# A change to a kernel

A Trainium2 kernel in raw Bass. Each change is traced through the code before it is run; then its result is given, and at the end why.

## The inputs

The reference program's inputs, by name, type and shape:

~~~text
L0_attn_x: float32 [4, 1024, 128]
L0_attn_ema_out: float32 [128]
L0_attn_logit_decay: float32 []
L0_attn_log_tau: float32 []
L0_attn_log_blend: float32 []
L0_attn_logit_blend_seq: float32 []
L0_ffn_router_W: float32 [128, 8]
L0_ffn_router_b: float32 [8]
L0_ffn_W1: float32 [8, 128, 512]
L0_ffn_b1: float32 [8, 512]
L0_ffn_W2: float32 [8, 512, 128]
L0_ffn_b2: float32 [8, 128]
L0_c: float32 [4, 128]
L0_wmod: float32 [128, 768]
~~~

## The kernel

This version passes the check below.

~~~python
import concourse.bass as bass
from concourse import mybir
from contextlib import ExitStack
f32, bf16, i32 = mybir.dt.float32, mybir.dt.bfloat16, mybir.dt.int32
ALU = mybir.AluOpType
ACT = mybir.ActivationFunctionType
AX = mybir.AxisListType
B, T, D = 4, 1024, 128
P = 128
NT = T // P
E, F = 8, 512
FC = F // P
TOKENS = B * T
TILES = (TOKENS + E * (P - 1)) // P
REGION = TOKENS + P
DUMMY = TILES - TOKENS // P
H2, X1, GG, TOK = 0, D, 2 * D, 3 * D
ROW = 3 * D + 4
LN_EPS = 1e-5
GELU_A = 0.044715
GELU_C = 0.7978845608028654
MASKED = -4.0
SLOTS = 6
SA, CA, GA, SB, CB, GB = range(6)
def wait_for(eng, sem, value):
    if not (isinstance(value, int) and value <= 0):
        eng.wait_ge(sem, value)
def build(nc, x_d, ema_d, decay_d, tau_d, blend_d, seq_d, rw_d, rb_d, w1_d, b1_d, w2_d, b2_d, c_d, wmod_d, out_d):
    ctx = ExitStack()
    with ctx:
        def sb(name, shape, dt=f32):
            return ctx.enter_context(nc.sbuf_tensor(name, shape, dt))
        def sem(name):
            return ctx.enter_context(nc.semaphore(name))
        rows_d = nc.dram_tensor("expert_rows", [E * REGION + DUMMY * P, ROW], f32, kind="Internal").ap()
        out_rows = out_d.rearrange("b t d -> (b t) d")
        ident = sb("ident", [P, P])
        ident_h = sb("ident_h", [P, P], bf16)
        mask_h = sb("mask_h", [P, P], bf16)
        before_h = sb("before_h", [P, P], bf16)
        ones_h = sb("ones_h", [P, P], bf16)
        ones = sb("ones", [P, P])
        minus_half = sb("minus_half", [P, NT])
        exp_less8 = sb("exp_less8", [P, NT, E])
        exp_base = sb("exp_base", [P, NT, E])
        row128 = sb("row128", [1, E, TOKENS // P])
        upto = sb("upto", [1, E, E])
        tile_no = sb("tile_no", [1, TILES, E])
        tok_no = sb("tok_no", [P, B * NT], i32)
        pad_row = sb("pad_row", [P, ROW])
        w1 = sb("w1", [P, E * F])
        w2 = sb("w2", [P, E * FC * D])
        b1 = sb("b1", [P, E * F])
        b2 = sb("b2", [P, E * D])
        rw = sb("rw", [P, E])
        rb = sb("rb", [P, E])
        wmod = sb("wmod", [P, 6 * D])
        mods = sb("mods", [P, B, 6, D])
        c4 = sb("c4", [B, D])
        sil = sb("sil", [P, 4, B])
        sil_b = sb("sil_b", [P, B, P])
        ema = sb("ema", [P, 4])
        scal = sb("scal", [P, 3])
        scal2 = sb("scal2", [P, 8])
        gsign = sb("gsign", [P, 2, D])
        gabs = sb("gabs", [P, 2, D])
        gmag = sb("gmag", [P, 2, D])
        xa = sb("xa", [P, NT, D])
        xr = sb("xr", [P, NT, D])
        st1 = sb("st1", [P, NT, 6])
        mv1 = sb("mv1", [P, NT, 2])
        var1 = sb("var1", [P, NT])
        rstd1 = sb("rstd1", [P, NT])
        nbias1 = sb("nbias1", [P, NT])
        xn1 = sb("xn1", [P, NT, D])
        hm1 = sb("hm1", [P, NT, D])
        h1 = sb("h1", [P, NT, D])
        sq = sb("sq", [P, NT, D])
        wg = sb("wg", [P, NT, D])
        th = sb("th", [P, NT, D])
        out2 = sb("out2", [P, NT, D])
        og = sb("og", [P, NT, D])
        junk = sb("junk", [P, NT, D])
        ss = sb("ss", [P, NT])
        ssc = sb("ssc", [P, NT])
        rn = sb("rn", [P, NT])
        on = sb("on", [P, NT, D])
        onT = sb("onT", [P, T])
        mx = sb("mx", [P, NT])
        fam1 = sb("fam1", [P, NT])
        fam = sb("fam", [P, NT])
        nov = sb("nov", [P, NT])
        gate = sb("gate", [P, NT])
        rows = sb("rows", [P, NT, ROW])
        st2 = sb("st2", [P, NT, 6])
        mv2 = sb("mv2", [P, NT, 2])
        var2 = sb("var2", [P, NT])
        rstd2 = sb("rstd2", [P, NT])
        nbias2 = sb("nbias2", [P, NT])
        xn2 = sb("xn2", [P, NT, D])
        hm2 = sb("hm2", [P, NT, D])
        h2T = sb("h2T", [P, T])
        lg = sb("lg", [P, NT, E])
        lmax = sb("lmax", [P, NT])
        lz = sb("lz", [P, NT, E])
        lexp = sb("lexp", [P, NT, E])
        lsum = sb("lsum", [P, NT])
        top = sb("top", [P, NT])
        cand = sb("cand", [P, NT, E])
        cmin = sb("cmin", [P, NT])
        hot = sb("hot", [P, NT, E], bf16)
        hot_new = sb("hot_new", [P, E])
        hot_sum = sb("hot_sum", [P, E], bf16)
        placed = sb("placed", [P, NT, E])
        placed2 = sb("placed2", [P, NT, E])
        posf = sb("posf", [P, NT])
        pos = sb("pos", [P, NT], i32)
        cnt = sb("cnt", [1, E])
        cmp1 = sb("cmp1", [1, E, TOKENS // P])
        ntile = sb("ntile", [1, E])
        cum = sb("cum", [1, E, E])
        tend = sb("tend", [1, E])
        past = sb("past", [1, TILES, E])
        past_n = sb("past_n", [1, TILES, E])
        ek = sb("ek", [1, TILES])
        skipped = sb("skipped", [1, TILES])
        rk = sb("rk", [1, TILES])
        rk2 = sb("rk2", [1, TILES])
        tile_exp = sb("tile_exp", [1, TILES], i32)
        tile_row = sb("tile_row", [1, TILES], i32)
        pad_at = sb("pad_at", [1, E], i32)
        tb = [sb(f"tb{s}", [P, ROW]) for s in range(SLOTS)]
        ob = [sb(f"ob{s}", [P, D]) for s in range(SLOTS)]
        h2s = [sb(f"h2s{s}", [P, P]) for s in range(2)]
        hid = [sb(f"hid{s}", [P, F]) for s in range(2)]
        hidT = [sb(f"hidT{s}", [P, F]) for s in range(2)]
        y1 = sb("y1", [P, D])
        y2 = sb("y2", [P, D])
        banks = ctx.enter_context(nc.psum_tensor("banks", [P, 8, 512], f32))
        p_turn = banks[:, 0:2, :].rearrange("p a n -> p (a n)")
        p_sim = [banks[:, 2:4, :].rearrange("p a n -> p (a n)"), banks[:, 4:6, :].rearrange("p a n -> p (a n)")]
        p_ema = banks[:, 6, 0:NT]
        p_logit = banks[:, 7, 0:NT * E].rearrange("p (t e) -> p t e", e=E)
        p_rank = banks[:, 7, NT * E:2 * NT * E].rearrange("p (t e) -> p t e", e=E)
        p_count = banks[:, 7, 0:E]
        p_h2T = [banks[:, a, 0:P] for a in (0, 1)]
        p_hid = [banks[:, a, :] for a in (2, 3)]
        p_hidT = [banks[:, a, :] for a in (4, 5)]
        p_y = [banks[:, a, 0:D] for a in (6, 7)]
        names = """ld_xa ld_xr ld_c ld_wmod ld_small ld_ema ld_w1 ld_w2 ld_b dummy_out pads_out rows_out
            pool_own consts ema_sq ema_ss ema_cl ema_rn ema_n c_T c_exp c_sil mod_ps mod_sb mods_ok scal_e scal_ok dve_prep
            bn1 mv1_d var1_d pw1 nb1 xn1_d hm1_d h1_d sq_d wg_d th_d out2_d og_d ss_d ssc_d pwn on_d
            tr1 onT_d ema_d2 sim_d mx_d fam1_d fam_d nov_d gate_d x1_d bn2 mv2_d var2_d pw2 nb2 xn2_d hm2_d h2_d
            tr2 h2T_d rt_d lg_d lmax_d lz_d lexp_d lsum_d top_d cand_d cmin_d hot_d rank_d hotn_d hots_d pl_d pl2_d posf_d pos_d
            gg_d tok_d cnt_d tab_own table_d
            t_h2T t_h2s t_hid t_hidb t_hidT t_hidr t_y t_y1 t_y2 t_fin put_turn""".split()
        S = {n: sem(n) for n in names}
        loaded = [sem(f"loaded{s}") for s in range(SLOTS)]
        stored = [sem(f"stored{s}") for s in range(SLOTS)]
        block = ctx.enter_context(nc.Block())
        def mod(b, which):
            return mods[:, b, which:which + 1, :].to_broadcast([P, NT, D]) if isinstance(b, int) else \
                mods[:, bass.ds(b, 1), which, :].to_broadcast([P, NT, D])
        def per_tile(col):
            return col.unsqueeze(2).to_broadcast([P, NT, D])
        def per_exp(col):
            return col.unsqueeze(2).to_broadcast([P, NT, E])
        def tile_at(i, j, d):
            q = 3 + j - d
            return 6 * i + q, q % SLOTS, i + q // SLOTS
        def steps(eng, step):
            for j in range(3, 6):
                step(-1, j)
            with eng.Fori(0, (TILES - 3) // SLOTS) as i:
                for j in range(SLOTS):
                    step(i, j)
            for j in range(3):
                step((TILES - 3) // SLOTS, j)
        def lives(i, j, d):
            n = tile_at(i, j, d)[0]
            return not isinstance(n, int) or 0 <= n < TILES
        def batches(eng, step):
            for b in range(B):
                step(b)
        def is_first(b):
            return isinstance(b, int) and b == 0
        def is_last(b):
            return isinstance(b, int) and b == B - 1
        @block.sync
        def _(sp):
            sp.dma_start(c4[:, :], c_d).then_inc(S["ld_c"], 16)
            sp.dma_start(xa[:, :, :], x_d[0].rearrange("(t p) d -> p t d", p=P)).then_inc(S["ld_xa"], 16)
            sp.dma_start(wmod[:, :], wmod_d).then_inc(S["ld_wmod"], 16)
            sp.dma_start(xr[:, :, :], x_d[0].rearrange("(t p) d -> p t d", p=P)).then_inc(S["ld_xr"], 16)
            sp.wait_ge(S["consts"], 1)
            sp.dma_start(rows_d[E * REGION:E * REGION + DUMMY * P, :].rearrange("(j p) c -> p j c", p=P),
                         pad_row[:, :].unsqueeze(1).to_broadcast([P, DUMMY, ROW])).then_inc(S["dummy_out"], 16)
            def step(b):
                src = x_d[b + 1] if isinstance(b, int) else x_d[bass.ds(b + 1, 1)].squeeze(0)
                src = src.rearrange("(t p) d -> p t d", p=P)
                sp.wait_ge(S["xn1_d"], 8 * b + 8)
                sp.dma_start(xa[:, :, :], src).then_inc(S["ld_xa"], 16)
                sp.wait_ge(S["x1_d"], 8 * b + 8)
                sp.dma_start(xr[:, :, :], src).then_inc(S["ld_xr"], 16)
            for b in range(B - 1):
                step(b)
            sp.wait_ge(S["table_d"], 1)
            for e in range(E):
                at = sp.value_load(pad_at[0:1, e:e + 1], min_val=0, max_val=E * REGION - P)
                sp.dma_start(rows_d[bass.ds(at, P), :], pad_row[:, :]).then_inc(S["pads_out"], 16)
            sp.wait_ge(S["rows_out"], 16 * B * NT)
            sp.wait_ge(S["pads_out"], 16 * E)
            sp.wait_ge(S["dummy_out"], 16)
            def load(n, slot, rnd):
                wait_for(sp, stored[slot], 16 * rnd if isinstance(rnd, int) and rnd <= 0 else rnd * 16)
                at = sp.value_load(tile_row[0:1, n:n + 1] if isinstance(n, int) else tile_row[0:1, bass.ds(n, 1)],
                                   min_val=0, max_val=E * REGION + (DUMMY - 1) * P)
                sp.dma_start(tb[slot][:, :], rows_d[bass.ds(at, P), :]).then_inc(loaded[slot], 16)
            steps(sp, lambda i, j: load(*tile_at(i, j, 0)) if lives(i, j, 0) else None)
            for slot in range(SLOTS):
                sp.wait_ge(stored[slot], 16 * ((TILES - 1 - slot) // SLOTS + 1))
        @block.gpsimd
        def _(pool):
            own = [0]
            def chain(ins):
                own[0] += 1
                ins.then_inc(S["pool_own"], 1)
                pool.wait_ge(S["pool_own"], own[0])
            chain(pool.memset(pad_row[:, :], 0.0))
            pool.memset(pad_row[:, TOK:TOK + 1].bitcast(i32), 1 << 20).then_inc(S["consts"], 1)
            pool.memset(minus_half[:, :], -0.5)
            chain(pool.memset(ones[:, :], 1.0))
            chain(pool.memset(ident[:, :], 0.0))
            pool.affine_select(out=ident[:, :], in_=ident[:, :], compare_op=ALU.not_equal, fill=1.0, base=0,
                               pattern=[[-1, P]], channel_multiplier=1).then_inc(S["consts"], 1)
            chain(pool.memset(ident_h[:, :], 0.0))
            chain(pool.memset(mask_h[:, :], 0.0))
            chain(pool.memset(before_h[:, :], 1.0))
            chain(pool.memset(ones_h[:, :], 1.0))
            pool.affine_select(out=ident_h[:, :], in_=ident_h[:, :], compare_op=ALU.not_equal, fill=1.0, base=0,
                               pattern=[[-1, P]], channel_multiplier=1).then_inc(S["consts"], 1)
            pool.affine_select(out=mask_h[:, :], in_=mask_h[:, :], compare_op=ALU.is_gt, fill=MASKED, base=0,
                               pattern=[[-1, P]], channel_multiplier=1).then_inc(S["consts"], 1)
            pool.affine_select(out=before_h[:, :], in_=before_h[:, :], compare_op=ALU.is_gt, fill=0.0, base=0,
                               pattern=[[1, P]], channel_multiplier=-1).then_inc(S["consts"], 1)
            chain(pool.memset(hot_sum[:, :], 0.0))
            chain(pool.memset(rows[:, :, TOK + 1:ROW], 0.0))
            def pow_half(out, in_, done):
                pool.tensor_tensor(out, in_, minus_half[:, 0:in_.shape[1]], ALU.pow).then_inc(done, 1)
            pool.wait_ge(S["var1_d"], 1)
            pow_half(rstd1[:, :], var1[:, :], S["pw1"])
            pool.wait_ge(S["ema_cl"], 1)
            pow_half(ema[:, 3:4], ema[:, 2:3], S["ema_rn"])
            big = dict(channel_multiplier=0, base=0, allow_small_or_imprecise_dtypes=True)
            pool.iota(exp_less8[:, :, :], [[0, NT], [1, E]], **{**big, "base": -E}).then_inc(S["consts"], 1)
            pool.iota(exp_base[:, :, :], [[0, NT], [REGION, E]], **big).then_inc(S["consts"], 1)
            pool.iota(row128[:, :, :], [[0, E], [P, TOKENS // P]], **big).then_inc(S["consts"], 1)
            pool.iota(tile_no[:, :, :], [[1, TILES], [0, E]], **big).then_inc(S["consts"], 1)
            pool.iota(tok_no[:, :], [[P, B * NT]], base=0, channel_multiplier=1).then_inc(S["consts"], 1)
            chain(pool.memset(upto[:, :, :], 1.0))
            pool.affine_select(out=upto[:, :, :], in_=upto[:, :, :], compare_op=ALU.is_ge, fill=0.0, base=0,
                               pattern=[[1, E], [-1, E]], channel_multiplier=0).then_inc(S["consts"], 1)
            def shift1(b):
                pool.wait_ge(S["hm1_d"], b + 1)
                if not is_first(b):
                    pool.wait_ge(S["out2_d"], b)
                pool.tensor_tensor(h1[:, :, :], hm1[:, :, :], mod(b, SA), ALU.add).then_inc(S["h1_d"], 1)
            def scatter(b):
                pool.wait_ge(S["tok_d"], b + 1)
                pool.wait_ge(S["gg_d"], NT * b + NT)
                pool.wait_ge(S["h2_d"], b + 1)
                pool.wait_ge(S["pos_d"], b + 1)
                for t in range(NT):
                    pool.indirect_dma_start(rows_d[:, :], bass.IndirectOffsetOnAxis(ap=pos[:, t:t + 1], axis=0),
                                            rows[:, t, :], None).then_inc(S["rows_out"], 16)
            shift1(0)
            def step(b):
                pool.wait_ge(S["ssc_d"], b + 1)
                if not is_first(b):
                    pool.wait_ge(S["on_d"], b)
                pow_half(rn[:, :], ssc[:, :], S["pwn"])
                if not is_first(b):
                    pool.wait_ge(S["x1_d"], 8 * b)
                pool.tensor_tensor(og[:, :, :], out2[:, :, :], mod(b, GA), ALU.mult).then_inc(S["og_d"], 1)
                if not is_last(b):
                    pool.wait_ge(S["var1_d"], b + 2)
                    pool.wait_ge(S["xn1_d"], 8 * b + 8)
                    pow_half(rstd1[:, :], var1[:, :], S["pw1"])
                if not is_first(b):
                    scatter(b - 1)
                if not is_last(b):
                    shift1(b + 1)
                pool.wait_ge(S["var2_d"], b + 1)
                pow_half(rstd2[:, :], var2[:, :], S["pw2"])
                pool.wait_ge(S["hm2_d"], b + 1)
                pool.tensor_tensor(rows[:, :, H2:H2 + D], hm2[:, :, :], mod(b, SB), ALU.add).then_inc(S["h2_d"], 1)
            batches(pool, step)
            scatter(B - 1)
            last_row = pool.snap(TOKENS - 1)
            def put(i, j):
                if not lives(i, j, 3):
                    return
                n, slot, rnd = tile_at(i, j, 3)
                pool.wait_ge(S["t_fin"], n + 1)
                pool.sem_inc(S["put_turn"], 1)
                pool.indirect_dma_start(out_rows, bass.IndirectOffsetOnAxis(ap=tb[slot][:, TOK:TOK + 1].bitcast(i32), axis=0),
                                        ob[slot][:, :], None, bounds_check=last_row, oob_is_err=False)\
                    .then_inc(stored[slot], 16)
            steps(pool, put)
        @block.scalar
        def _(act):
            act.dma_start(scal[:, 0:1], tau_d.unsqueeze(0).to_broadcast([P, 1])).then_inc(S["ld_small"], 16)
            act.dma_start(scal[:, 1:2], blend_d.unsqueeze(0).to_broadcast([P, 1])).then_inc(S["ld_small"], 16)
            act.dma_start(scal[:, 2:3], seq_d.unsqueeze(0).to_broadcast([P, 1])).then_inc(S["ld_small"], 16)
            act.dma_start(ema[:, 0:1], ema_d.unsqueeze(1)).then_inc(S["ld_ema"], 16)
            act.dma_start(rw[:, :], rw_d).then_inc(S["ld_small"], 16)
            act.dma_start(rb[:, :], rb_d.unsqueeze(0).to_broadcast([P, E])).then_inc(S["ld_small"], 16)
            act.wait_ge(S["c_T"], 1)
            act.activation(sil[:, 0, :], banks[:, 7, 0:B], ACT.Exp, scale=-1.0).then_inc(S["c_exp"], 1)
            act.wait_ge(S["ld_small"], 80)
            act.activation(scal2[:, 0:1], scal[:, 0:1], ACT.Exp).then_inc(S["scal_e"], 1)
            act.activation(scal2[:, 1:3], scal[:, 1:3], ACT.Exp, scale=-1.0).then_inc(S["scal_e"], 1)
            def normed(b, src, out, rstd, nbias, ready, done, used):
                act.wait_ge(ready, b + 1)
                if not is_first(b):
                    act.wait_ge(used, b)
                for t in range(NT):
                    act.activation(out[:, t, :], src(t), ACT.Identity, bias=nbias[:, t:t + 1],
                                   scale=rstd[:, t:t + 1]).then_inc(done, 1)
            def normed1(b):
                normed(b, lambda t: xa[:, t, :], xn1, rstd1, nbias1, S["nb1"], S["xn1_d"], S["hm1_d"])
            def mods_out(b):
                act.wait_ge(S["mod_ps"], b + 1)
                act.activation(mods[:, b, :, :].rearrange("p a d -> p (a d)"), p_sim[b % 2][:, 0:6 * D], ACT.Copy)\
                   .then_inc(S["mod_sb"], 1)
            mods_out(0)
            normed1(0)
            for b in range(1, B):
                mods_out(b)
            act.dma_start(w1[:, :].rearrange("p (e f) -> p e f", e=E), w1_d.rearrange("e d f -> d e f")).then_inc(S["ld_w1"], 16)
            act.dma_start(w2[:, :].rearrange("p (e c d) -> p e c d", e=E, c=FC),
                          w2_d.rearrange("e (c p) d -> p e c d", p=P)).then_inc(S["ld_w2"], 16)
            act.dma_start(b1[:, :], b1_d.rearrange("e f -> (e f)").unsqueeze(0).to_broadcast([P, E * F])).then_inc(S["ld_b"], 16)
            act.dma_start(b2[:, :], b2_d.rearrange("e d -> (e d)").unsqueeze(0).to_broadcast([P, E * D])).then_inc(S["ld_b"], 16)
            def router_exp(b):
                act.wait_ge(S["lz_d"], b + 1)
                act.activation(lexp[:, :, :], lz[:, :, :], ACT.Exp).then_inc(S["lexp_d"], 1)
            def row_gates(b):
                act.wait_ge(S["top_d"], b + 1)
                src = mods[:, b, GB, :] if isinstance(b, int) else mods[:, bass.ds(b, 1), GB, :].squeeze(1)
                for t in range(NT):
                    act.activation(rows[:, t, GG:GG + D], src, ACT.Copy, scale=top[:, t:t + 1]).then_inc(S["gg_d"], 1)
                toks = tok_no[:, b * NT:b * NT + NT] if isinstance(b, int) else tok_no[:, bass.ds(b * NT, NT)]
                act.activation(rows[:, :, TOK:TOK + 1].bitcast(i32).squeeze(2), toks, ACT.Copy).then_inc(S["tok_d"], 1)
            def step(b):
                act.wait_ge(S["h1_d"], b + 1)
                if not is_first(b):
                    act.wait_ge(S["wg_d"], b)
                act.activation(sq[:, :, :], h1[:, :, :], ACT.Square).then_inc(S["sq_d"], 1)
                if not is_first(b):
                    router_exp(b - 1)
                act.wait_ge(S["wg_d"], b + 1)
                act.activation(th[:, :, :], wg[:, :, :], ACT.Tanh, scale=GELU_C * GELU_A).then_inc(S["th_d"], 1)
                act.wait_ge(S["out2_d"], b + 1)
                if not is_first(b):
                    act.wait_ge(S["ssc_d"], b)
                    act.wait_ge(S["ss_d"], 8 * b)
                for t in range(NT):
                    act.activation(junk[:, t, :], out2[:, t, :], ACT.Square, accum_out=ss[:, t:t + 1]).then_inc(S["ss_d"], 1)
                if not is_first(b):
                    row_gates(b - 1)
                for a in range(2):
                    act.wait_ge(S["tr1"], 2 * b + a + 1)
                    if a == 0 and not is_first(b):
                        act.wait_ge(S["sim_d"], 8 * b)
                    act.activation(onT[:, 512 * a:512 * a + 512], p_turn[:, 512 * a:512 * a + 512], ACT.Copy)\
                       .then_inc(S["onT_d"], 1)
                if not is_last(b):
                    normed1(b + 1)
                act.wait_ge(S["fam_d"], b + 1)
                act.activation(nov[:, :], fam[:, :], ACT.Exp, scale=scal2[:, 4:5]).then_inc(S["nov_d"], 1)
                normed(b, lambda t: rows[:, t, X1:X1 + D], xn2, rstd2, nbias2, S["nb2"], S["xn2_d"], S["hm2_d"])
                for a in range(2):
                    act.wait_ge(S["tr2"], 2 * b + a + 1)
                    if a == 0 and not is_first(b):
                        act.wait_ge(S["rt_d"], b)
                    act.activation(h2T[:, 512 * a:512 * a + 512], p_turn[:, 512 * a:512 * a + 512], ACT.Copy)\
                       .then_inc(S["h2T_d"], 1)
            act.wait_ge(S["scal_ok"], 1)
            batches(act, step)
            router_exp(B - 1)
            row_gates(B - 1)
            def tile_step(i, j):
                if lives(i, j, 0):
                    n, slot, _ = tile_at(i, j, 0)
                    act.wait_ge(S["t_h2T"], n + 1)
                    wait_for(act, S["t_hid"], n - 1)
                    act.activation(h2s[slot % 2][:, :], p_h2T[slot % 2], ACT.Copy).then_inc(S["t_h2s"], 1)
                if lives(i, j, 2):
                    n, slot, _ = tile_at(i, j, 2)
                    act.wait_ge(S["t_hidT"], n + 1)
                    wait_for(act, S["t_y"], n - 1)
                    act.activation(hidT[slot % 2][:, :], p_hidT[slot % 2], ACT.Relu).then_inc(S["t_hidr"], 1)
            steps(act, tile_step)
        @block.vector
        def _(dve):
            prep = [0]
            def chain(ins):
                prep[0] += 1
                ins.then_inc(S["dve_prep"], 1)
                dve.wait_ge(S["dve_prep"], prep[0])
            def stats(src, st, mv, var, done_bn, done_mv, done_var, b, used):
                for t in range(NT):
                    dve.bn_stats(st[:, t, :], src(t)).then_inc(done_bn, 1)
                dve.wait_ge(done_bn, 8 * b + 8)
                if not is_first(b):
                    dve.wait_ge(used, b)
                for t in range(NT):
                    dve.bn_aggr(mv[:, t, :], st[:, t, :]).then_inc(done_mv, 1)
                dve.wait_ge(done_mv, 8 * b + 8)
                dve.tensor_scalar(var[:, :], mv[:, :, 1], LN_EPS, None, ALU.add).then_inc(done_var, 1)
            def norm1(b):
                dve.wait_ge(S["ld_xa"], 16 * b + 16)
                stats(lambda t: xa[:, t, :], st1, mv1, var1, S["bn1"], S["mv1_d"], S["var1_d"], b, S["nb1"])
                dve.wait_ge(S["pw1"], b + 1)
                dve.scalar_tensor_tensor(nbias1[:, :], mv1[:, :, 0], -1.0, rstd1[:, :], ALU.mult, ALU.mult).then_inc(S["nb1"], 1)
            def scale1(b):
                dve.wait_ge(S["xn1_d"], 8 * b + 8)
                if not is_first(b):
                    dve.wait_ge(S["h1_d"], b)
                dve.tensor_tensor(hm1[:, :, :], xn1[:, :, :], mod(b, CA), ALU.mult).then_inc(S["hm1_d"], 1)
            def mods_fix(b):
                dve.wait_ge(S["mod_sb"], b + 1)
                c = mods[:, b, CA::3, :]
                g = mods[:, b, GA::3, :]
                dve.tensor_scalar(c, c, 1.0, None, ALU.add).then_inc(S["mods_ok"], 1)
                dve.tensor_scalar(gsign[:, :, :], g, 0.0, 2.0, ALU.is_ge, ALU.mult).then_inc(S["mods_ok"], 1)
                dve.scalar_tensor_tensor(gabs[:, :, :], g, -1.0, g, ALU.mult, ALU.max).then_inc(S["mods_ok"], 1)
                dve.wait_ge(S["mods_ok"], 6 * b + 3)
                dve.tensor_scalar(gmag[:, 0, :], gabs[:, 0, :], 0.25, 0.5, ALU.max, ALU.mult).then_inc(S["mods_ok"], 1)
                dve.tensor_scalar(gmag[:, 1, :], gabs[:, 1, :], 0.25, None, ALU.max).then_inc(S["mods_ok"], 1)
                dve.wait_ge(S["mods_ok"], 6 * b + 5)
                dve.scalar_tensor_tensor(g, gsign[:, :, :], -1.0, gmag[:, :, :], ALU.add, ALU.mult).then_inc(S["mods_ok"], 1)
                dve.wait_ge(S["mods_ok"], 6 * b + 6)
            dve.wait_ge(S["c_exp"], 1)
            chain(dve.tensor_scalar(sil[:, 1, :], sil[:, 0, :], 1.0, None, ALU.add))
            chain(dve.reciprocal(sil[:, 2, :], sil[:, 1, :]))
            chain(dve.tensor_tensor(sil[:, 3, :], sil[:, 2, :], banks[:, 7, 0:B], ALU.mult))
            dve.tensor_copy(sil_b[:, :, :], sil[:, 3, :].unsqueeze(2).to_broadcast([P, B, P])).then_inc(S["c_sil"], 1)
            norm1(0)
            dve.wait_ge(S["ld_ema"], 16)
            dve.tensor_tensor(ema[:, 1:2], ema[:, 0:1], ema[:, 0:1], ALU.mult).then_inc(S["ema_sq"], 1)
            mods_fix(0)
            scale1(0)
            dve.wait_ge(S["ema_ss"], 1)
            dve.tensor_scalar(ema[:, 2:3], banks[:, 6, 0:1], 1e-24, None, ALU.max).then_inc(S["ema_cl"], 1)
            for b in range(1, B):
                mods_fix(b)
            dve.wait_ge(S["scal_e"], 2)
            chain(dve.tensor_scalar(scal2[:, 4:5], scal2[:, 0:1], -1.0, None, ALU.mult))
            chain(dve.tensor_scalar(scal[:, 1:3], scal2[:, 1:3], 1.0, None, ALU.add))
            chain(dve.reciprocal(scal2[:, 5:7], scal[:, 1:3]))
            dve.tensor_scalar(scal[:, 1:3], scal2[:, 5:7], -1.0, 1.0, ALU.mult, ALU.add).then_inc(S["scal_ok"], 1)
            dve.wait_ge(S["ema_rn"], 1)
            dve.tensor_tensor(ema[:, 1:2], ema[:, 0:1], ema[:, 3:4], ALU.mult).then_inc(S["ema_n"], 1)
            alpha, w_seq, not_alpha, not_w = scal2[:, 5:6], scal2[:, 6:7], scal[:, 1:2], scal[:, 2:3]
            dve.wait_ge(S["scal_ok"], 1)
            dve.wait_ge(S["consts"], 11)
            def router_a(b):
                dve.wait_ge(S["rt_d"], b + 1)
                dve.tensor_tensor(lg[:, :, :], p_logit, rb[:, :].unsqueeze(1).to_broadcast([P, NT, E]), ALU.add)\
                   .then_inc(S["lg_d"], 1)
                dve.wait_ge(S["lg_d"], b + 1)
                dve.tensor_reduce(lmax[:, :], lg[:, :, :], AX.X, ALU.max).then_inc(S["lmax_d"], 1)
                dve.wait_ge(S["lmax_d"], b + 1)
                dve.tensor_tensor(lz[:, :, :], lg[:, :, :], per_exp(lmax[:, :]), ALU.subtract).then_inc(S["lz_d"], 1)
                dve.wait_ge(S["lz_d"], b + 1)
                dve.scalar_tensor_tensor(cand[:, :, :], lz[:, :, :], 0.0, exp_less8[:, :, :], ALU.is_equal, ALU.mult)\
                   .then_inc(S["cand_d"], 1)
                dve.wait_ge(S["cand_d"], b + 1)
                dve.tensor_reduce(cmin[:, :], cand[:, :, :], AX.X, ALU.min).then_inc(S["cmin_d"], 1)
                dve.wait_ge(S["cmin_d"], b + 1)
                dve.tensor_tensor(hot[:, :, :], exp_less8[:, :, :], per_exp(cmin[:, :]), ALU.is_equal).then_inc(S["hot_d"], 1)
            def router_b(b):
                dve.wait_ge(S["lexp_d"], b + 1)
                dve.tensor_reduce(lsum[:, :], lexp[:, :, :], AX.X, ALU.add).then_inc(S["lsum_d"], 1)
                dve.wait_ge(S["lsum_d"], b + 1)
                dve.reciprocal(top[:, :], lsum[:, :]).then_inc(S["top_d"], 1)
            def place(b):
                dve.wait_ge(S["rank_d"], b + 1)
                dve.tensor_tensor(placed[:, :, :], p_rank, exp_base[:, :, :], ALU.add).then_inc(S["pl_d"], 1)
                dve.tensor_reduce(hot_new[:, :], hot[:, :, :].rearrange("p t e -> p e t"), AX.X, ALU.add).then_inc(S["hotn_d"], 1)
                dve.wait_ge(S["pl_d"], b + 1)
                dve.tensor_tensor(placed2[:, :, :], placed[:, :, :], hot[:, :, :], ALU.mult).then_inc(S["pl2_d"], 1)
                dve.wait_ge(S["hotn_d"], b + 1)
                dve.tensor_tensor(hot_sum[:, :], hot_sum[:, :], hot_new[:, :], ALU.add).then_inc(S["hots_d"], 1)
                dve.wait_ge(S["pl2_d"], b + 1)
                dve.tensor_reduce(posf[:, :], placed2[:, :, :], AX.X, ALU.add).then_inc(S["posf_d"], 1)
                dve.wait_ge(S["posf_d"], b + 1)
                dve.tensor_copy(pos[:, :], posf[:, :]).then_inc(S["pos_d"], 1)
            def step(b):
                dve.wait_ge(S["sq_d"], b + 1)
                dve.scalar_tensor_tensor(wg[:, :, :], sq[:, :, :], 1.0 / GELU_A, h1[:, :, :], ALU.add, ALU.mult)\
                   .then_inc(S["wg_d"], 1)
                if not is_first(b):
                    router_a(b - 1)
                dve.wait_ge(S["th_d"], b + 1)
                if not is_first(b):
                    dve.wait_ge(S["og_d"], b)
                dve.scalar_tensor_tensor(out2[:, :, :], th[:, :, :], 1.0, h1[:, :, :], ALU.add, ALU.mult)\
                   .then_inc(S["out2_d"], 1)
                if not is_first(b):
                    router_b(b - 1)
                dve.wait_ge(S["ss_d"], 8 * b + 8)
                dve.tensor_scalar(ssc[:, :], ss[:, :], 4e-24, None, ALU.max).then_inc(S["ssc_d"], 1)
                if not is_first(b):
                    place(b - 1)
                if not is_last(b):
                    dve.wait_ge(S["ld_xa"], 16 * b + 32)
                    stats(lambda t: xa[:, t, :], st1, mv1, var1, S["bn1"], S["mv1_d"], S["var1_d"], b + 1, S["nb1"])
                dve.wait_ge(S["pwn"], b + 1)
                if not is_first(b):
                    dve.wait_ge(S["tr1"], 2 * b)
                dve.tensor_tensor(on[:, :, :], out2[:, :, :], per_tile(rn[:, :]), ALU.mult).then_inc(S["on_d"], 1)
                if not is_last(b):
                    dve.wait_ge(S["pw1"], b + 2)
                    dve.scalar_tensor_tensor(nbias1[:, :], mv1[:, :, 0], -1.0, rstd1[:, :], ALU.mult, ALU.mult)\
                       .then_inc(S["nb1"], 1)
                for t in range(NT):
                    dve.wait_ge(S["sim_d"], 8 * b + t + 1)
                    dve.tensor_reduce(mx[:, t:t + 1], p_sim[t % 2][:, 0:(t + 1) * P], AX.X, ALU.max).then_inc(S["mx_d"], 1)
                    if t == 3 and not is_last(b):
                        scale1(b + 1)
                dve.wait_ge(S["ema_d2"], b + 1)
                dve.wait_ge(S["mx_d"], 9 * b + 8)
                dve.tensor_copy(mx[0:1, 0:1], p_ema[0:1, 0:1]).then_inc(S["mx_d"], 1)
                dve.tensor_scalar(fam1[:, :], p_ema, not_w, None, ALU.mult).then_inc(S["fam1_d"], 1)
                dve.wait_ge(S["fam1_d"], b + 1)
                dve.wait_ge(S["mx_d"], 9 * b + 9)
                dve.scalar_tensor_tensor(fam[:, :], mx[:, :], w_seq, fam1[:, :], ALU.mult, ALU.add).then_inc(S["fam_d"], 1)
                dve.wait_ge(S["nov_d"], b + 1)
                dve.tensor_scalar(gate[:, :], nov[:, :], alpha, not_alpha, ALU.mult, ALU.add).then_inc(S["gate_d"], 1)
                dve.wait_ge(S["gate_d"], b + 1)
                dve.wait_ge(S["og_d"], b + 1)
                dve.wait_ge(S["ld_xr"], 16 * b + 16)
                if not is_first(b):
                    dve.wait_ge(S["rows_out"], 16 * NT * b)
                for t in range(NT):
                    dve.scalar_tensor_tensor(rows[:, t, X1:X1 + D], og[:, t, :], gate[:, t:t + 1], xr[:, t, :],
                                             ALU.mult, ALU.add).then_inc(S["x1_d"], 1)
                dve.wait_ge(S["x1_d"], 8 * b + 8)
                stats(lambda t: rows[:, t, X1:X1 + D], st2, mv2, var2, S["bn2"], S["mv2_d"], S["var2_d"], b, S["nb2"])
                dve.wait_ge(S["pw2"], b + 1)
                dve.scalar_tensor_tensor(nbias2[:, :], mv2[:, :, 0], -1.0, rstd2[:, :], ALU.mult, ALU.mult).then_inc(S["nb2"], 1)
                dve.wait_ge(S["xn2_d"], 8 * b + 8)
                dve.tensor_tensor(hm2[:, :, :], xn2[:, :, :], mod(b, CB), ALU.mult).then_inc(S["hm2_d"], 1)
            batches(dve, step)
            router_a(B - 1)
            router_b(B - 1)
            place(B - 1)
            own = [0]
            def tab(ins):
                own[0] += 1
                ins.then_inc(S["tab_own"], 1)
                dve.wait_ge(S["tab_own"], own[0])
            dve.wait_ge(S["cnt_d"], 1)
            tab(dve.tensor_copy(cnt[:, :], p_count[0:1, :]))
            tab(dve.tensor_tensor(cmp1[:, :, :], cnt[:, :].unsqueeze(2).to_broadcast([1, E, TOKENS // P]), row128[:, :, :], ALU.is_gt))
            tab(dve.tensor_reduce(ntile[:, :], cmp1[:, :, :], AX.X, ALU.add))
            tab(dve.tensor_tensor(cum[:, :, :], upto[:, :, :], ntile[:, :].unsqueeze(1).to_broadcast([1, E, E]), ALU.mult))
            tab(dve.tensor_reduce(tend[:, :], cum[:, :, :], AX.X, ALU.add))
            tab(dve.tensor_tensor(past[:, :, :], tile_no[:, :, :], tend[:, :].unsqueeze(1).to_broadcast([1, TILES, E]), ALU.is_ge))
            tab(dve.tensor_reduce(ek[:, :], past[:, :, :], AX.X, ALU.add))
            tab(dve.tensor_tensor(past_n[:, :, :], past[:, :, :], ntile[:, :].unsqueeze(1).to_broadcast([1, TILES, E]), ALU.mult))
            tab(dve.tensor_reduce(skipped[:, :], past_n[:, :, :], AX.X, ALU.add))
            tab(dve.tensor_tensor(rk[:, :], tile_no[:, :, 0], skipped[:, :], ALU.subtract))
            tab(dve.tensor_scalar(rk2[:, :], rk[:, :], float(P), None, ALU.mult))
            tab(dve.scalar_tensor_tensor(tile_row[:, :], ek[:, :], float(REGION), rk2[:, :], ALU.mult, ALU.add))
            tab(dve.tensor_scalar(tile_exp[:, :], ek[:, :], float(E - 1), None, ALU.min))
            dve.tensor_tensor(pad_at[:, :], cnt[:, :], exp_base[0:1, 0, :], ALU.add).then_inc(S["table_d"], 1)
            dve.wait_ge(S["table_d"], 1)
            dve.wait_ge(S["ld_b"], 32)
            def expert(n):
                return dve.value_load(tile_exp[0:1, n:n + 1] if isinstance(n, int) else tile_exp[0:1, bass.ds(n, 1)],
                                      min_val=0, max_val=E - 1)
            def tile_step(i, j):
                if lives(i, j, 1):
                    n, slot, _ = tile_at(i, j, 1)
                    e = expert(n)
                    dve.wait_ge(S["t_hid"], n + 1)
                    wait_for(dve, S["t_hidT"], n - 1)
                    dve.tensor_tensor(hid[slot % 2][:, :], p_hid[slot % 2], b1[:, bass.ds(e * F, F)], ALU.add)\
                       .then_inc(S["t_hidb"], 1)
                if lives(i, j, 3):
                    n, slot, _ = tile_at(i, j, 3)
                    e = expert(n)
                    dve.wait_ge(S["t_y"], n + 1)
                    dve.tensor_tensor(y1[:, :], p_y[slot % 2], b2[:, bass.ds(e * D, D)], ALU.add).then_inc(S["t_y1"], 1)
                    dve.wait_ge(S["t_y1"], n + 1)
                    dve.tensor_tensor(y2[:, :], y1[:, :], tb[slot][:, GG:GG + D], ALU.mult).then_inc(S["t_y2"], 1)
                    dve.wait_ge(S["t_y2"], n + 1)
                    dve.tensor_tensor(ob[slot][:, :], y2[:, :], tb[slot][:, X1:X1 + D], ALU.add).then_inc(S["t_fin"], 1)
            steps(dve, tile_step)
        @block.tensor
        def _(pe):
            pe.wait_ge(S["consts"], 2)
            pe.wait_ge(S["ld_c"], 16)
            pe.transpose(banks[:, 7, 0:B], c4[:, :], ident[0:B, 0:B]).then_inc(S["c_T"], 1)
            pe.wait_ge(S["c_sil"], 1)
            pe.wait_ge(S["ld_wmod"], 16)
            for b in range(B):
                if b >= 2:
                    pe.wait_ge(S["mod_sb"], b - 1)
                pe.matmul(p_sim[b % 2][:, 0:512], sil_b[:, b, :], wmod[:, 0:512], start=True, stop=True)
                pe.matmul(p_sim[b % 2][:, 512:6 * D], sil_b[:, b, :], wmod[:, 512:6 * D], start=True, stop=True)\
                  .then_inc(S["mod_ps"], 1)
                if b == 0:
                    pe.wait_ge(S["ema_sq"], 1)
                    pe.matmul(banks[:, 6, 0:1], ones[:, :], ema[:, 1:2], start=True, stop=True).then_inc(S["ema_ss"], 1)
            pe.wait_ge(S["consts"], 5)
            pe.wait_ge(S["ema_n"], 1)
            pe.wait_ge(S["mod_sb"], B)
            pe.wait_ge(S["ld_small"], 80)
            def turn(src, b, done, free, extra=None):
                for t in range(NT):
                    if t % 4 == 0:
                        wait_for(pe, free, 2 * b + t // 4 + (0 if extra is None else extra))
                    ins = pe.transpose(p_turn[:, t * P:(t + 1) * P], src(t), ident[:, :])
                    if t % 4 == 3:
                        ins.then_inc(done, 1)
            def rank(b):
                pe.wait_ge(S["hot_d"], b + 1)
                pe.wait_ge(S["lg_d"], b + 1)
                if not is_first(b):
                    pe.wait_ge(S["hots_d"], b)
                pe.matmul(p_rank, before_h[:, :], hot[:, :, :], start=True, stop=False)
                for t in range(NT - 1):
                    n = NT - 1 - t
                    pe.matmul(p_rank[:, t + 1:NT, :], ones_h[:, :], hot[:, t:t + 1, :].to_broadcast([P, n, E]),
                              start=False, stop=False)
                pe.matmul(p_rank, ones_h[:, :], hot_sum[:, :].unsqueeze(1).to_broadcast([P, NT, E]),
                          start=False, stop=True).then_inc(S["rank_d"], 1)
            def step(b):
                if not is_first(b):
                    rank(b - 1)
                pe.wait_ge(S["on_d"], b + 1)
                for t in range(NT):
                    if t % 4 == 0 and not is_first(b):
                        pe.wait_ge(S["h2T_d"], 2 * (b - 1) + t // 4 + 1)
                    ins = pe.transpose(p_turn[:, t * P:(t + 1) * P], on[:, t, :], ident[:, :])
                    if t % 4 == 3:
                        ins.then_inc(S["tr1"], 1)
                for t in range(NT):
                    if t >= 2:
                        pe.wait_ge(S["mx_d"], 9 * b + t - 1)
                    elif not is_first(b):
                        pe.wait_ge(S["mx_d"], 9 * (b - 1) + 7 + t)
                    if t % 4 == 0:
                        pe.wait_ge(S["onT_d"], 2 * b + t // 4 + 1)
                    mine = onT[:, t * P:(t + 1) * P]
                    n = (t + 1) * P
                    for c in range(0, n, 512):
                        m = min(512, n - c)
                        last = c + m == n
                        ins = pe.matmul(p_sim[t % 2][:, c:c + m], mine, onT[:, c:c + m], start=True, stop=not last)
                        if last:
                            ins = pe.matmul(p_sim[t % 2][:, n - P:n], ident_h[:, :], mask_h[:, :], start=False, stop=True)
                    ins.then_inc(S["sim_d"], 1)
                if not is_first(b):
                    pe.wait_ge(S["fam_d"], b)
                for t in range(NT):
                    ins = pe.matmul(p_ema[:, t:t + 1], onT[:, t * P:(t + 1) * P], ema[:, 1:2], start=True, stop=True)
                ins.then_inc(S["ema_d2"], 1)
                pe.wait_ge(S["h2_d"], b + 1)
                for t in range(NT):
                    if t % 4 == 0:
                        pe.wait_ge(S["onT_d"], 2 * b + t // 4 + 1)
                    ins = pe.transpose(p_turn[:, t * P:(t + 1) * P], rows[:, t, H2:H2 + D], ident[:, :])
                    if t % 4 == 3:
                        ins.then_inc(S["tr2"], 1)
                if not is_first(b):
                    pe.wait_ge(S["pl_d"], b)
                for t in range(NT):
                    if t % 4 == 0:
                        pe.wait_ge(S["h2T_d"], 2 * b + t // 4 + 1)
                    ins = pe.matmul(p_logit[:, t, :], h2T[:, t * P:(t + 1) * P], rw[:, :], start=True, stop=True)
                ins.then_inc(S["rt_d"], 1)
            batches(pe, step)
            rank(B - 1)
            pe.wait_ge(S["pl_d"], B)
            pe.wait_ge(S["hots_d"], B)
            pe.matmul(p_count, ones_h[:, :], hot_sum[:, :], start=True, stop=True).then_inc(S["cnt_d"], 1)
            pe.wait_ge(S["table_d"], 1)
            pe.wait_ge(S["ld_w1"], 16)
            pe.wait_ge(S["ld_w2"], 16)
            def expert(n):
                return pe.value_load(tile_exp[0:1, n:n + 1] if isinstance(n, int) else tile_exp[0:1, bass.ds(n, 1)],
                                     min_val=0, max_val=E - 1)
            def tile_step(i, j):
                if lives(i, j, 0):
                    n, slot, rnd = tile_at(i, j, 0)
                    pe.wait_ge(loaded[slot], (rnd + 1) * 16)
                    wait_for(pe, S["t_h2s"], n - 1)
                    pe.transpose(p_h2T[slot % 2], tb[slot][:, H2:H2 + D], ident[:, :]).then_inc(S["t_h2T"], 1)
                if lives(i, j, 1):
                    n, slot, _ = tile_at(i, j, 1)
                    e = expert(n)
                    pe.wait_ge(S["t_h2s"], n + 1)
                    wait_for(pe, S["t_hidb"], n - 1)
                    pe.matmul(p_hid[slot % 2], h2s[slot % 2][:, :], w1[:, bass.ds(e * F, F)], start=True, stop=True)\
                      .then_inc(S["t_hid"], 1)
                if lives(i, j, 2):
                    n, slot, _ = tile_at(i, j, 2)
                    pe.wait_ge(S["t_hidb"], n + 1)
                    wait_for(pe, S["t_hidr"], n - 1)
                    for c in range(FC):
                        ins = pe.transpose(p_hidT[slot % 2][:, c * P:(c + 1) * P], hid[slot % 2][:, c * P:(c + 1) * P], ident[:, :])
                    ins.then_inc(S["t_hidT"], 1)
                if lives(i, j, 3):
                    n, slot, _ = tile_at(i, j, 3)
                    e = expert(n)
                    pe.wait_ge(S["t_hidr"], n + 1)
                    wait_for(pe, S["t_y1"], n)
                    for c in range(FC):
                        ins = pe.matmul(p_y[slot % 2], hidT[slot % 2][:, c * P:(c + 1) * P],
                                        w2[:, bass.ds(e * FC * D + c * D, D)], start=(c == 0), stop=(c == FC - 1))
                    ins.then_inc(S["t_y"], 1)
            steps(pe, tile_step)
_INS = ["L0_attn_x", "L0_attn_ema_out", "L0_attn_logit_decay", "L0_attn_log_tau", "L0_attn_log_blend",
        "L0_attn_logit_blend_seq", "L0_ffn_router_W", "L0_ffn_router_b", "L0_ffn_W1", "L0_ffn_b1", "L0_ffn_W2",
        "L0_ffn_b2", "L0_c", "L0_wmod"]
def kernel(**inputs):
    import numpy as np
    import concourse.bacc as bacc
    from concourse.bass_utils import run_bass_kernel_spmd as run
    nc = bacc.Bacc("TRN2", target_bir_lowering=False, num_devices=1)
    arrays, args = {}, []
    for name in _INS:
        a = np.ascontiguousarray(inputs[name])
        a = a.reshape(a.shape or (1,))
        arrays[f"in_{name}"] = a
        args.append(nc.dram_tensor(f"in_{name}", a.shape, mybir.dt.from_np(a.dtype), kind="ExternalInput").ap())
    args.append(nc.dram_tensor("out_x", (B, T, D), f32, kind="ExternalOutput").ap())
    build(nc, *args)
    return run(nc, [arrays], core_ids=[0]).results[0]["out_x"]
~~~

## The check

Each version is built for the chip and then run in the instruction-level simulator with its race detector on. The run must end, and the outputs must be finite and agree with the reference within bounds. A version can fail by a data race, a semaphore race, a deadlock, NaN or inf, wrong values, a read of memory that it has not written, or a refusal by the build. The simulator fills memory that was never written with NaN and refuses most reads of bytes that still belong to an earlier tile.

## Change 1, to the kernel above

~~~diff
--- before.py
+++ after.py
@@ -212,11 +212,17 @@
             sp.wait_ge(S["pads_out"], 16 * E)
             sp.wait_ge(S["dummy_out"], 16)
             def load(n, slot, rnd):
-                wait_for(sp, stored[slot], 16 * rnd if isinstance(rnd, int) and rnd <= 0 else rnd * 16)
+                wait_for(sp, stored[slot], rnd * 16)
                 at = sp.value_load(tile_row[0:1, n:n + 1] if isinstance(n, int) else tile_row[0:1, bass.ds(n, 1)],
                                    min_val=0, max_val=E * REGION + (DUMMY - 1) * P)
                 sp.dma_start(tb[slot][:, :], rows_d[bass.ds(at, P), :]).then_inc(loaded[slot], 16)
-            steps(sp, lambda i, j: load(*tile_at(i, j, 0)) if lives(i, j, 0) else None)
+            for slot in range(SLOTS):
+                load(slot, slot, 0)
+            with sp.Fori(1, TILES // SLOTS) as i:
+                for slot in range(SLOTS):
+                    load(i * SLOTS + slot, slot, i)
+            for n in range(TILES // SLOTS * SLOTS, TILES):
+                load(n, n % SLOTS, n // SLOTS)
             for slot in range(SLOTS):
                 sp.wait_ge(stored[slot], 16 * ((TILES - 1 - slot) // SLOTS + 1))
         @block.gpsimd
@@ -399,7 +405,6 @@
                 if lives(i, j, 2):
                     n, slot, _ = tile_at(i, j, 2)
                     act.wait_ge(S["t_hidT"], n + 1)
-                    wait_for(act, S["t_y"], n - 1)
                     act.activation(hidT[slot % 2][:, :], p_hidT[slot % 2], ACT.Relu).then_inc(S["t_hidr"], 1)
             steps(act, tile_step)
         @block.vector
@@ -712,7 +717,7 @@
                 if lives(i, j, 2):
                     n, slot, _ = tile_at(i, j, 2)
                     pe.wait_ge(S["t_hidb"], n + 1)
-                    wait_for(pe, S["t_hidr"], n - 1)
+                    wait_for(pe, S["t_hidr"], n)
                     for c in range(FC):
                         ins = pe.transpose(p_hidT[slot % 2][:, c * P:(c + 1) * P], hid[slot % 2][:, c * P:(c + 1) * P], ident[:, :])
                     ins.then_inc(S["t_hidT"], 1)
@@ -720,7 +725,8 @@
                     n, slot, _ = tile_at(i, j, 3)
                     e = expert(n)
                     pe.wait_ge(S["t_hidr"], n + 1)
-                    wait_for(pe, S["t_y1"], n)
+                    if isinstance(n, int):
+                        wait_for(pe, S["t_y1"], n - 1)
                     for c in range(FC):
                         ins = pe.matmul(p_y[slot % 2], hidT[slot % 2][:, c * P:(c + 1) * P],
                                         w2[:, bass.ds(e * FC * D + c * D, D)], start=(c == 0), stop=(c == FC - 1))
~~~

### Trace

1. The diff in order, with TILES = (4096 + 8·127)//128 = 39, SLOTS = 6 and (TILES-3)//SLOTS = 6.
   - SP `load`: the wait expression becomes `rnd * 16`; touches `stored[slot]`.
   - SP driver: `steps` becomes six static loads, `Fori(1, 6)` of six, then n in range(36, 39); touches `tile_row`, `tb`, `loaded`, `stored`.
   - ACT stage 2: the wait on `t_y` at n-1 goes; touches `hidT[n%2]`.
   - PE stage 2: the wait on `t_hidr` becomes n instead of n-1; touches banks 4 and 5.
   - PE stage 3: the wait on `t_y1` becomes n-1, and only for an int n; touches banks 6 and 7.

2. The load's wait value. For int `rnd` = 0 the value is 0, and `wait_for` skips values of 0 or less. The old conditional gave `16 * rnd` or `rnd * 16`, which are equal. Nothing changes here.

3. The tiles SP now loads. The static part gives n = 0..5, slots 0..5, round 0. The loop at i = 1 gives n = 6..11, waiting `stored[slot] >= 16`; at i = 3, n = 18..23, waiting 48; at i = 5, n = 30..35, waiting 80. The tail gives n = 36, 37, 38 with slots 0, 1, 2 and round 6, waiting 96. All 39 tiles appear once, in the old order.
   The old driver gave n = 0..2 statically and q = 3..8 in the loop, so tile 7 had slot 1 and round 1 as now. The largest loop index into `tile_row` is 35, below 39. `i * SLOTS + slot` and `i * 16` are the same kinds of expression as the old `6 * i + q` and `rnd * 16`.

4. Can early loading overwrite a live `tb` slot, or starve a wait? Load n+6 waits for the put of n, which follows `pool.wait_ge(S["t_fin"], n + 1)`, after the DVE reads of GG and X1. The PE transpose of that tile precedes everything leading to `t_fin`. `loaded[slot]` therefore never has two DMAs in flight, and neither does `stored[slot]`, since put n+6 needs load n+6. This matters because the Trainium skill's page on DMA warns that two in-flight transfers on one semaphore can satisfy a wait early. The final SP waits are 16·7 for slots 0..2 (38//6 + 1 = 7) and 16·6 for slots 3..5 ((38-3)//6 + 1 = 6, (38-5)//6 + 1 = 6), which match the puts.

5. ACT without `t_y`. The write is `act.activation(hidT[slot % 2][:, :], p_hidT[slot % 2], ACT.Relu)` for tile n. The older reader of that buffer is the four-matmul group of tile n-2. Is that read over?
   At step m PE runs stage 0 of tile m, stage 1 of m-1, stage 2 of m-2 and stage 3 of m-3. Group n-2 runs at step n+1; the transposes of n run at step n+2, so they are issued later. ACT still has `act.wait_ge(S["t_hidT"], n + 1)`, and that increment sits on the last transpose of n.
   Issue order alone would not be enough. The Trainium skill's page on TensorE states that MATMULs start and complete in program order, a transpose being a MATMUL, and that only LDWEIGHTS is pulled ahead. Pulling ahead makes a read of `hidT` earlier, never later. For n = 2: group 0 at step 3, transposes of 2 at step 4, relu(2) afterwards. For n = 38: group 36 is in the tail at i = 6, j = 0 (step 39), and the transposes of 38 are at i = 6, j = 1 (step 40). The write is ordered by `t_hidT`.

6. PE stage 2 at `t_hidr >= n`. Could this close a cycle? At step n+2, PE needs relu(n-1), which ACT runs at its step n+1. Before it ACT does h2s(n+1), needing `t_h2T >= n+2` from PE step n+1 and `t_hid >= n` from PE step n. Relu(n-1) needs the transposes of n-1, also PE step n+1. All of these precede the wait.
   Stage 3 at step n+1 handled tile n-1 and already waited for `t_hidr >= n`. The new wait adds nothing that can block. For n = 0 (i = -1, j = 5, q = 6) the value is int 0 and is skipped. The p_hidT reuse needed only relu(n-2), so it is more than covered.

7. PE stage 3 without the in-loop `t_y1` wait. At d = 3, q = j, so the loop gives n = 0..35, all symbolic and all without the wait; the tail gives 36, 37, 38 as ints, waiting 35, 36, 37. Matmul group k writes bank 6 + k%2. The conflicting reader is `y1` of tile k-2, through `p_y[slot % 2]`. What orders the two for k = 2..35?
   Group k is at PE step k+3. Just before it, stage 2 of tile k+1 does `pe.wait_ge(S["t_hidb"], n + 1)`, that is `t_hidb >= k+2`. This means the DVE bias add of tile k+1 has completed. DVE runs that at its step k+2; at step k+1 it ran stage 3 of tile k-2, including `dve.wait_ge(S["t_y1"], n + 1)` with n = k-2. DVE thus held a completed y1(k-2) before the bias add whose increment PE consumes.

8. Numbers for step 7. k = 2: PE step 5, tile 3, `t_hidb >= 4`; hidb(3) is at DVE step 4, after y1(0) at step 3. k = 20: tile 21, `t_hidb >= 22`; hidb(21) follows y1(18). k = 35: tile 36 is alive in stage 2 at i = 5, j = 5 (q = 6), `t_hidb >= 37`; hidb(36) follows y1(33). No trip lacks the covering stage 2. In the tail the explicit wait covers k = 36..38, including k = 38, where stage 2 is dead: `t_y1 >= 37` means y1(36) is done.

9. Could PE write a bank while DVE reads it, given that y1(k-1) may now run beside group k? Those are banks 6 + (k-1)%2 and 6 + k%2, always different. The Trainium skill's page on PSUM makes bank × quadrant the unit of collision, so this pair is clean. Each group has its own bank with `start=(c == 0)`, so no clear reaches another open sum.

10. First use of banks 6 and 7. `p_ema`, `p_logit`, `p_rank` and `p_count` lie there; the last reader is the `cnt` copy, chained by `tab` before `table_d`, on which PE waits before the tile phase. Groups 0 and 1 need no more.

11. Weighing. The riskiest new access is the in-loop matmul into `p_y`, closed by `t_hidb >= k+2` together with DVE's own `t_y1` wait. The `hidT` rewrite is closed by `t_hidT` and TensorE's completion order. The SP rewrite yields the same loads and waits. No fault follows, so the forecast is a pass, with a small remainder for the builder's handling of the new loop form.

Verdict before the run: it passes the check (chance of passing: 91 in 100).

### Result

The version passed the check.

## Why change 1 passed

A near version failed with a data race:

~~~text
PsumBankConflict: PSUM bank conflict (core 0): PE WRITE(banks) and the earlier DVE READ(banks) both use PSUM bank 6, partitions 0-31, and nothing orders them: the earlier instruction is DVE instruction #501 and engine PE is only synchronized with DVE instructions through #500.
Prior Instruction I-2002 : DVE TensorTensor out=[dt.float32@y1_set:[[128, 128], [1, 128]]] in=[dt.float32@banks_set+3072:[[4096, 128], [1, 128]], dt.float32@b2_set:R[DVE_tmp_2007][[1024, 128], [1, 128]]] op=AluOpType.add  update:S[t_y1]++1
[cut]
~~~

From that version to this one:

~~~diff
--- before.py
+++ after.py
@@ -726,4 +726,6 @@
                     e = expert(n)
                     pe.wait_ge(S["t_hidr"], n + 1)
+                    if isinstance(n, int):
+                        wait_for(pe, S["t_y1"], n - 1)
                     for c in range(FC):
                         ins = pe.matmul(p_y[slot % 2], hidT[slot % 2][:, c * P:(c + 1) * P],
~~~

The riskiest place is PE's group for tile k, which writes bank 6 + k%2, last read by DVE's `y1` add of tile k-2. In `Fori` n is symbolic, so the restored wait is not emitted. There PE's stage 2 of tile k+1 waits for `t_hidb` at k+2. DVE issues that bias add after `dve.wait_ge(S["t_y1"], n + 1)` for tile k-2, so the read is over.

The last group, k = 38, has no such cover, since stage 2 of tile 39 does not exist. PE's latest `t_hidb` wait is 39, for tile 38. In its step 39 DVE runs the bias add of tile 38 first and `y1` of tile 36 second. The near version lacked the int-only wait and failed there. Its message names a `y1` read at `banks_set+3072`, bank 6, with PE synchronized through DVE #500 but not #501. That fits this pair, though the tile number is not printed, so tile 36 is likely. In the tail `wait_for(pe, S["t_y1"], n - 1)` now asks for 37, which means `y1` of tile 36 is done.

The deciding rule is in the message, and the Trainium skill's page on PSUM agrees: two engines on one bank and quadrant must be ordered.

On a chip. No chip run of this version is shown, and a pass in the simulator leaves that open.

The trace in hindsight. The forecast was right. Steps 7 and 8 decided it: they found the cover in the loop and gave k = 38 as the tile where stage 2 is dead and the explicit wait is needed.

Step 6 is false in "Stage 3 at step n+1 handled tile n-1 and already waited for `t_hidr >= n`". Stage 3 at step n+1 handles tile n-2 and waited for n-1, so the new stage 2 wait is stronger by one. The rest of that step still closes the cycle question: relu of n-1 needs only PE work up to step n+1.

The pass settles the doubt left in step 11 about the builder and the new loop form.

To carry over. When a wait on a PSUM bank's reader is kept only for static tail tiles, trace which other stage's wait covers the symbolic tiles, and check the last tile separately, where that stage no longer exists.
